# Context key/value projection split over two partition halves, and rebalancing of the feed-forward tail: per-token scale arithmetic and final normalisation slots

A Trainium2 kernel in raw Bass, reviewed for correctness before it was run.

## The reference

~~~python
import numpy as np
import jax
import jax.numpy as jnp
def _softmax(x, axis=-1):
    return jax.nn.softmax(x, axis=axis)
def _gelu(x):
    return jax.nn.gelu(x, approximate=True)
def _silu(x):
    return jax.nn.silu(x)
def _sigmoid(x):
    return jax.nn.sigmoid(x)
def _layernorm(x, axis=-1, eps=1e-05):
    m = jnp.mean(x, axis=axis, keepdims=True)
    v = jnp.var(x, axis=axis, keepdims=True)
    return (x - m) / jnp.sqrt(v + eps)
def _scatter_add(tgt, idx, src, axis=0):
    return tgt.at[idx].add(src)
def _segment_sum(src, seg, n):
    return jax.ops.segment_sum(src, seg, n)
kernel_name = 'mk_decoder_postln_d1_seqx_r8_c48b53'
def setup_inputs(seed: int=0):
    np.random.seed(seed)
    _w = jnp.asarray
    def _rec_inputs():
        import jax
        import jax.numpy as jnp
        _rk = jax.random.key(seed)
        x = -0.0003929 + 0.9999 * jax.random.normal(jax.random.fold_in(_rk, 1), (64, 64, 256), jnp.float32)
        _lenS = 64 - jax.random.randint(jax.random.fold_in(_rk, 7), (64,), 0, max(1, 64 // 4) + 1, jnp.int32)
        _lenS2 = 64 - jax.random.randint(jax.random.fold_in(_rk, 8), (64,), 0, max(1, 64 // 4) + 1, jnp.int32)
        _ctx_2048P = jax.random.normal(jax.random.fold_in(_rk, 11), (64, 16, 256), jnp.float32)
        _ctx_2048c = jax.random.dirichlet(jax.random.fold_in(_rk, 511), 0.3 * jnp.ones((16,), jnp.float32), (64, 64))
        _ctx_2048t = jnp.einsum('bsk,bkd->bsd', _ctx_2048c, _ctx_2048P)
        _ctx_2048t = _ctx_2048t * jax.lax.rsqrt(jnp.mean(jnp.square(_ctx_2048t)) + 1e-12) * 0.953939
        ctx_2048 = -1.39393e-06 + 0.999914 * (_ctx_2048t + 0.3 * jax.random.normal(jax.random.fold_in(_rk, 611), (64, 64, 256), jnp.float32))
        itok_BxS_0_1023 = jax.random.randint(jax.random.fold_in(_rk, 12), (64, 64), 0, 128, jnp.int32)
        return (x, ctx_2048, itok_BxS_0_1023)
    x, ctx_2048, itok_BxS_0_1023 = _rec_inputs()
    def _L0_attn_setup():
        import jax, jax.numpy as jnp
        import numpy as np
        import math
        N_HEAD = 16
        N_EMBD = 256
        HEAD_DIM = 128
        N_LAYER = 24
        EPS = 1e-05
        def _get_alibi_slopes(n_heads):
            def pow2(n):
                start = 2 ** (-2 ** (-(math.log2(n) - 3)))
                return [start * start ** i for i in range(n)]
            if math.log2(n_heads).is_integer():
                return pow2(n_heads)
            c = 2 ** math.floor(math.log2(n_heads))
            s = pow2(c)
            extra = _get_alibi_slopes(2 * c)
            return s + extra[0::2][:n_heads - c]
        ALIBI_SLOPES = jnp.asarray(np.array(_get_alibi_slopes(N_HEAD), dtype=np.float32))
        def rmsnorm(x, w, eps=EPS):
            xf = x.astype(jnp.float32)
            out = xf * jax.lax.rsqrt(jnp.mean(xf * xf, axis=-1, keepdims=True) + eps)
            return (out * w.astype(jnp.float32)).astype(x.dtype)
        key = jax.random.key(seed)
        ks = jax.random.split(key, 8)
        B, T, C, H, D = (2, 256, N_EMBD, N_HEAD, HEAD_DIM)
        sc = 1.0 / math.sqrt(C)
        proj_std = 0.5 / math.sqrt(C) / math.sqrt(N_LAYER)
        return {'x': jax.random.normal(ks[0], (B, T, C), jnp.float32), 'Wq': jax.random.normal(ks[1], (C, H * D), jnp.float32) * sc, 'Wk': jax.random.normal(ks[2], (C, H * D), jnp.float32) * sc, 'Wv': jax.random.normal(ks[3], (C, H * D), jnp.float32) * sc, 'Wproj': jax.random.normal(ks[4], (H * D, C), jnp.float32) * proj_std, 'q_rms_w': jnp.ones((D,), jnp.float32), 'k_rms_w': jnp.ones((D,), jnp.float32), 'subln_w': jnp.ones((D,), jnp.float32)}
    _L0_attn_all = _L0_attn_setup()
    _L0_attn_in = {k: v for k, v in _L0_attn_all.items() if k in ('Wq', 'Wk', 'Wv', 'Wproj', 'q_rms_w', 'k_rms_w', 'subln_w')}
    del _L0_attn_all
    def _L0_xattn_setup():
        import jax, jax.numpy as jnp
        import numpy as np
        B, Lq, Lk = (2, 512, 128)
        Q_DIM, KV_DIM = (256, 256)
        H, HD = (16, 128)
        KVC, QC, R = (64, 96, 64)
        LOOKBACK = 8
        NEG = -1e+30
        def _rope(x, L):
            half = x.shape[-1] // 2
            inv_freq = 1.0 / 10000.0 ** (jnp.arange(half, dtype=jnp.float32) / half)
            ang = jnp.arange(L, dtype=jnp.float32)[:, None] * inv_freq
            cos, sin = (jnp.cos(ang), jnp.sin(ang))
            x1, x2 = (x[..., :half], x[..., half:])
            return jnp.concatenate([x1 * cos - x2 * sin, x1 * sin + x2 * cos], axis=-1)
        key = jax.random.key(seed)
        ks = jax.random.split(key, 11)
        def w(k, shape, fan_in):
            return jax.random.normal(k, shape, jnp.float32) / np.sqrt(fan_in).astype(np.float32)
        return {'q': jax.random.normal(ks[0], (B, Lq, Q_DIM), jnp.float32), 'kv': jax.random.normal(ks[1], (B, Lk, KV_DIM), jnp.float32), 'seg_id': jnp.sort(jax.random.randint(ks[2], (B, Lq), 0, Lk), axis=-1), 'W_kvc': w(ks[3], (KV_DIM, KVC), KV_DIM), 'W_dq': w(ks[4], (Q_DIM, QC), Q_DIM), 'W_uq': w(ks[5], (QC, H * HD), QC), 'W_qr': w(ks[6], (QC, H * R), QC), 'W_uk': w(ks[7], (KVC, H * HD), KVC), 'W_kr': w(ks[8], (KVC, R), KVC), 'W_uv': w(ks[9], (KVC, H * HD), KVC), 'W_o': w(ks[10], (H * HD, Q_DIM), H * HD)}
    _L0_xattn_all = _L0_xattn_setup()
    _L0_xattn_in = {k: v for k, v in _L0_xattn_all.items() if k in ('W_kvc', 'W_dq', 'W_uq', 'W_qr', 'W_uk', 'W_kr', 'W_uv', 'W_o')}
    del _L0_xattn_all
    def _L0_ffn_setup():
        import jax, jax.numpy as jnp
        import numpy as np
        EPS = 1e-05
        def _quant_weight(w):
            scale = jnp.mean(jnp.abs(w)) + EPS
            wq = jnp.clip(jnp.round(w / scale), -1.0, 1.0) * scale
            return w + jax.lax.stop_gradient(wq - w)
        def _quant_act(x):
            scale = jnp.maximum(jnp.max(jnp.abs(x), axis=-1, keepdims=True), EPS) / 127.0
            xq = jnp.clip(jnp.round(x / scale), -128.0, 127.0) * scale
            return x + jax.lax.stop_gradient(xq - x)
        def bitlinear(x, w):
            return jnp.einsum('bsi,oi->bso', _quant_act(x), _quant_weight(w))
        key = jax.random.key(seed)
        k1, k2, k3, k4 = jax.random.split(key, 4)
        d_model, d_ff = (256, 1024)
        B, S = (4, 256)
        x = jax.random.normal(k1, (B, S, d_model), dtype=jnp.float32)
        w_gate = jax.random.normal(k2, (d_ff, d_model), dtype=jnp.float32) * 0.02
        w_up = jax.random.normal(k3, (d_ff, d_model), dtype=jnp.float32) * 0.02
        w_down = jax.random.normal(k4, (d_model, d_ff), dtype=jnp.float32) * 0.02
        return {'x': x, 'w_gate': w_gate, 'w_up': w_up, 'w_down': w_down}
    _L0_ffn_all = _L0_ffn_setup()
    _L0_ffn_in = {k: v for k, v in _L0_ffn_all.items() if k in ('w_gate', 'w_up', 'w_down')}
    del _L0_ffn_all
    return {'x': x, 'ctx_2048': ctx_2048, 'itok_BxS_0_1023': itok_BxS_0_1023, 'L0_attn_Wq': _L0_attn_in['Wq'], 'L0_attn_Wk': _L0_attn_in['Wk'], 'L0_attn_Wv': _L0_attn_in['Wv'], 'L0_attn_Wproj': _L0_attn_in['Wproj'], 'L0_attn_q_rms_w': _L0_attn_in['q_rms_w'], 'L0_attn_k_rms_w': _L0_attn_in['k_rms_w'], 'L0_attn_subln_w': _L0_attn_in['subln_w'], 'L0_xattn_W_kvc': _L0_xattn_in['W_kvc'], 'L0_xattn_W_dq': _L0_xattn_in['W_dq'], 'L0_xattn_W_uq': _L0_xattn_in['W_uq'], 'L0_xattn_W_qr': _L0_xattn_in['W_qr'], 'L0_xattn_W_uk': _L0_xattn_in['W_uk'], 'L0_xattn_W_kr': _L0_xattn_in['W_kr'], 'L0_xattn_W_uv': _L0_xattn_in['W_uv'], 'L0_xattn_W_o': _L0_xattn_in['W_o'], 'L0_ffn_w_gate': _L0_ffn_in['w_gate'], 'L0_ffn_w_up': _L0_ffn_in['w_up'], 'L0_ffn_w_down': _L0_ffn_in['w_down']}
def reference(x, ctx_2048, itok_BxS_0_1023, L0_attn_Wq, L0_attn_Wk, L0_attn_Wv, L0_attn_Wproj, L0_attn_q_rms_w, L0_attn_k_rms_w, L0_attn_subln_w, L0_xattn_W_kvc, L0_xattn_W_dq, L0_xattn_W_uq, L0_xattn_W_qr, L0_xattn_W_uk, L0_xattn_W_kr, L0_xattn_W_uv, L0_xattn_W_o, L0_ffn_w_gate, L0_ffn_w_up, L0_ffn_w_down):
    import jax
    import jax.numpy as jnp
    def _L0_attn_ref(x, Wq, Wk, Wv, Wproj, q_rms_w, k_rms_w, subln_w):
        import jax, jax.numpy as jnp
        import numpy as np
        import math
        N_HEAD = 16
        N_EMBD = 256
        HEAD_DIM = 128
        N_LAYER = 24
        EPS = 1e-05
        def _get_alibi_slopes(n_heads):
            def pow2(n):
                start = 2 ** (-2 ** (-(math.log2(n) - 3)))
                return [start * start ** i for i in range(n)]
            if math.log2(n_heads).is_integer():
                return pow2(n_heads)
            c = 2 ** math.floor(math.log2(n_heads))
            s = pow2(c)
            extra = _get_alibi_slopes(2 * c)
            return s + extra[0::2][:n_heads - c]
        ALIBI_SLOPES = jnp.asarray(np.array(_get_alibi_slopes(N_HEAD), dtype=np.float32))
        def rmsnorm(x, w, eps=EPS):
            xf = x.astype(jnp.float32)
            out = xf * jax.lax.rsqrt(jnp.mean(xf * xf, axis=-1, keepdims=True) + eps)
            return (out * w.astype(jnp.float32)).astype(x.dtype)
        B, T, C = x.shape
        H, D = (N_HEAD, HEAD_DIM)
        q = (x @ Wq).reshape(B, T, H, D)
        k = (x @ Wk).reshape(B, T, H, D)
        v = (x @ Wv).reshape(B, T, H, D)
        q = rmsnorm(q, q_rms_w)
        k = rmsnorm(k, k_rms_w)
        idx = jnp.arange(T)
        dist = jnp.maximum(idx[:, None] - idx[None, :], 0).astype(jnp.float32)
        bias = -dist[None, :, :] * ALIBI_SLOPES[:, None, None]
        causal = idx[:, None] >= idx[None, :]
        scale = 1.0 / math.sqrt(D)
        scores = jnp.einsum('bthd,bshd->bhts', q, k) * scale + bias[None]
        scores = jnp.where(causal[None, None], scores, -jnp.inf)
        attn = jax.nn.softmax(scores, axis=-1)
        y = jnp.einsum('bhts,bshd->bhtd', attn, v)
        y = rmsnorm(y, subln_w)
        y = y.transpose(0, 2, 1, 3).reshape(B, T, H * D)
        return y @ Wproj
    def _L0_xattn_ref(q, kv, seg_id, W_kvc, W_dq, W_uq, W_qr, W_uk, W_kr, W_uv, W_o):
        import jax, jax.numpy as jnp
        import numpy as np
        B, Lq, Lk = (2, 512, 128)
        Q_DIM, KV_DIM = (256, 256)
        H, HD = (16, 128)
        KVC, QC, R = (64, 96, 64)
        LOOKBACK = 8
        NEG = -1e+30
        def _rope(x, L):
            half = x.shape[-1] // 2
            inv_freq = 1.0 / 10000.0 ** (jnp.arange(half, dtype=jnp.float32) / half)
            ang = jnp.arange(L, dtype=jnp.float32)[:, None] * inv_freq
            cos, sin = (jnp.cos(ang), jnp.sin(ang))
            x1, x2 = (x[..., :half], x[..., half:])
            return jnp.concatenate([x1 * cos - x2 * sin, x1 * sin + x2 * cos], axis=-1)
        b, lq, _ = q.shape
        lk = kv.shape[1]
        kv_c = kv @ W_kvc
        q_c = q @ W_dq
        q_nope = (q_c @ W_uq).reshape(b, lq, H, HD).transpose(0, 2, 1, 3)
        q_rope = (q_c @ W_qr).reshape(b, lq, H, R).transpose(0, 2, 1, 3)
        k_nope = (kv_c @ W_uk).reshape(b, lk, H, HD)
        v = (kv_c @ W_uv).reshape(b, lk, H, HD)
        k_rope = kv_c @ W_kr
        q_rope = _rope(q_rope, lq)
        k_rope = _rope(k_rope, lk)
        scale = 1.0 / np.sqrt(HD + R).astype(np.float32)
        scores = (jnp.einsum('bhqd,bkhd->bhqk', q_nope, k_nope) + jnp.einsum('bhqr,bkr->bhqk', q_rope, k_rope)) * scale
        k_ids = jnp.arange(lk)[None, None, :]
        qs = seg_id[:, :, None]
        good = (k_ids <= qs) & (k_ids >= qs - LOOKBACK)
        scores = jnp.where(good[:, None, :, :], scores, NEG)
        attn = jax.nn.softmax(scores, axis=-1)
        out = jnp.einsum('bhqk,bkhd->bqhd', attn, v).reshape(b, lq, H * HD)
        return out @ W_o
    def _L0_ffn_ref(x, w_gate, w_up, w_down):
        import jax, jax.numpy as jnp
        import numpy as np
        EPS = 1e-05
        def _quant_weight(w):
            scale = jnp.mean(jnp.abs(w)) + EPS
            wq = jnp.clip(jnp.round(w / scale), -1.0, 1.0) * scale
            return w + jax.lax.stop_gradient(wq - w)
        def _quant_act(x):
            scale = jnp.maximum(jnp.max(jnp.abs(x), axis=-1, keepdims=True), EPS) / 127.0
            xq = jnp.clip(jnp.round(x / scale), -128.0, 127.0) * scale
            return x + jax.lax.stop_gradient(xq - x)
        def bitlinear(x, w):
            return jnp.einsum('bsi,oi->bso', _quant_act(x), _quant_weight(w))
        gate = jax.nn.sigmoid(bitlinear(x, w_gate))
        up = bitlinear(x, w_up)
        h = gate * up
        return bitlinear(h, w_down)
    x = _layernorm(x + _L0_attn_ref(x, L0_attn_Wq, L0_attn_Wk, L0_attn_Wv, L0_attn_Wproj, L0_attn_q_rms_w, L0_attn_k_rms_w, L0_attn_subln_w), axis=-1)
    x = _layernorm(x + _L0_xattn_ref(x, ctx_2048, itok_BxS_0_1023, L0_xattn_W_kvc, L0_xattn_W_dq, L0_xattn_W_uq, L0_xattn_W_qr, L0_xattn_W_uk, L0_xattn_W_kr, L0_xattn_W_uv, L0_xattn_W_o), axis=-1)
    x = _layernorm(x + _L0_ffn_ref(x, L0_ffn_w_gate, L0_ffn_w_up, L0_ffn_w_down), axis=-1)
    return x
_drawn_inputs = setup_inputs
def setup_inputs(seed=0):
    import zlib
    import numpy as np
    out = dict(_drawn_inputs(seed))
    spreads = {'L0_attn_q_rms_w': (1.0, 0.2),
     'L0_attn_k_rms_w': (1.0, 0.2),
     'L0_attn_subln_w': (1.0, 0.2)}
    factors = {'L0_ffn_w_gate': 8.0}
    for name, (base, spread) in spreads.items():
        noise = np.random.default_rng([zlib.crc32(name.encode()), seed]).standard_normal(out[name].shape)
        drawn = base * np.exp(spread * noise) if base else spread * noise
        out[name] = jnp.asarray(drawn.astype(out[name].dtype))
    for name, factor in factors.items():
        out[name] = (out[name] * factor).astype(out[name].dtype)
    return out
~~~

## The kernel before

This version passed the check below.

Parts that the change does not touch are left out, as marked.

~~~python
import concourse.bass as bass
from concourse import mybir
from concourse.alu_op_type import AluOpType as ALU
from contextlib import ExitStack
F32 = mybir.dt.float32
BF16 = mybir.dt.bfloat16
F16 = mybir.dt.float16
I32 = mybir.dt.int32
ACT = mybir.ActivationFunctionType
AX = mybir.AxisListType.X
P = 128
B, T, C = 64, 64, 256
TOK = B * T
H, D = 16, 128
CC = C // P
TILE = 512
NT = TOK // TILE
PB = TILE // P
HT = TILE // 2
NB = TOK // P
BT = TILE // T
KVC, QC, R = 64, 96, 64
HP = H // 2
DFF = 1024
FC = DFF // P
EPS = 1e-5
SCALE = (D + R) ** -0.5
NEG = -1e30
EXP_LN = "natural_log_exp_and_others"
LOOKBACK = 8
WCOLS = 3 * CC * D + C
MAGIC = 12582912.0
MAGIC16 = 1536.0
PASSES = ((0, 0), (0, 1), (1, 0))
# ... lines 35 to 56 left out
def build(nc, a, out):
    ctx = ExitStack()
    with ctx:
        def sem(name):
            return ctx.enter_context(nc.semaphore(name))
        def sb(name, shape, dt, where=ctx):
            return where.enter_context(nc.sbuf_tensor(name, shape, dt))
        X = sb("X", [P, NB, C], F32)
# ... lines 65 to 75 left out
def self_attention(nc, a, X, norm, ident, eps_col, late, sem, sb, part):
    xT = sb("xT", [P, 2, CC, TOK], BF16)
    W = sb("W", [P, 2, 2, WCOLS], BF16)
# ... lines 79 to 96 left out
    def ps(name, n=TILE):
        return part.enter_context(nc.psum_tensor(name, [P, n], F32))
# ... lines 99 to 112 left out
    MASK_AT = NT - 1
    LOW_AT = 20
    W_AT = (4, 5)
    WP = WCOLS // len(W_AT)
    HL = 8
    STEPS = HL * NT
# ... lines 119 to 123 left out
    with nc.Block() as block:
        @block.sync
        def _(sp):
# ... lines 127 to 129 left out
            def load_w(h):
                sp.dma_start(w_stage[:, :], a["wqkvp"][h * P:(h + 1) * P, :] if isinstance(h, int)
                             else a["wqkvp"][bass.ds(h * P, P), :]).then_inc(s_wld, 16)
            load_x(0)
            load_w(0)
# ... lines 135 to 147 left out
            for dst, src, signal in late["loads"]:
                sp.dma_start(dst, src).then_inc(signal, 16)
            csrc = a["ctxT"].rearrange("(c p) t -> p c t", p=P)
            for i in range(2):
# ... lines 152 to 157 left out
        def _(pe):
            def project(dst, i, parity, tok):
                last = None
                for c in range(CC):
# ... lines 162 to 171 left out
            def slot(g, j, n, has):
# ... lines 173 to 223 left out
                if has(1):
                    s = (j - 1) % 2
                    wait(pe, s_ql, n)
                    wait(pe, s_kl, n)
                    wait(pe, s_ve, n + 1 if has(0) else n)
                    wait(pe, s_bias, n - 1)
                    q_parts, k_parts = (high_of(q, s), ql[:, s, :]), (kh[:, s, :], kl[:, s, :])
# ... lines 231 to 257 left out
        def _(act):
            def high_x(i):
                act.wait_ge(s_xld[i % 2], 16 * (i // 2 + 1))
                nc.scalar.activation(xT[:, 0, :, i * TILE:(i + 1) * TILE], x_stage[:, i % 2], ACT.Copy).then_inc(s_xhi, 1)
            def high_w(h, parity, part_):
                cols = slice(part_ * WP, (part_ + 1) * WP)
                if part_ == 0:
                    wait(act, s_wsc, h + 1)
                nc.scalar.activation(W[:, parity, 0, cols], w_stage[:, cols], ACT.Copy).then_inc(s_whi, 1)
            def slot(g, j, n, has):
                if has(3):
# ... lines 269 to 272 left out
                    wait(act, s_proj, n - 3)
                    nc.scalar.activation(y[:, :].rearrange("d (m e n) -> d m e n", m=PB // 2, e=2), by_pair, ACT.Copy).then_inc(s_ye, 1)
                if has(0):
                    wait(act, s_q, n + 1)
# ... lines 277 to 288 left out
                if has(0):
# ... lines 290 to 292 left out
                    wait(act, s_s, n - 1)
                    nc.scalar.activation(q[:, j % 2, :], qkssP[:, :], ACT.Copy).then_inc(s_qe, 1)
                if has(1) or has(3):
                    cols = slice(0 if has(1) else PB, 2 * PB if has(3) else PB)
                    wait(act, s_mean, n)
                    wait(act, s_bias, n - 1 if has(2) else n - 2)
                    wait(act, s_acc, n - 3)
                    nc.scalar.activation(r[:, cols], mean_sq[:, cols], ACT.Ln).then_inc(s_rln, 1)
                    wait(act, s_rln, n)
                    nc.scalar.activation(r[:, cols], r[:, cols], ACT.Exp, scale=-0.5).then_inc(s_r, 1)
                if has(2):
                    wait(act, s_pt, n - 1)
                    wait(act, s_y, n - 2)
                    nc.scalar.activation(pth[:, :], pyP[:, 0:HT], ACT.Copy).then_inc(s_pte, 1)
                if has(0):
                    wait(act, s_s, n - 1)
                    nc.scalar.activation(kh[:, j % 2, :], kP[:, :], ACT.Copy, scale=qkw[:, 3:4]).then_inc(s_ke, 1)
                    wait(act, s_kss, n + 1)
                    wait(act, s_srk, n - 1)
                    nc.scalar.activation(rk[:, j % 2, :], qkssP[:, 0:HT], ACT.Ln, bias=eps_col[:, :], scale=1.0 / D).then_inc(s_kln, 1)
                    wait(act, s_kln, n + 1)
                    nc.scalar.activation(rk[:, j % 2, :], rk[:, j % 2, :], ACT.Exp, scale=-0.5).then_inc(s_rk, 1)
# ... lines 315 to 326 left out
        def _(dve):
# ... lines 328 to 354 left out
            def slot(g, j, n, has):
                if has(2):
# ... lines 357 to 360 left out
                    wait(dve, s_rk, n - 1)
                    nc.vector.tensor_tensor(svP[:, 0:HT], svP[:, 0:HT], rk[:, j % 2, :], ALU.mult).then_inc(s_srk, 1)
                    wait(dve, s_srk, n - 1)
                    wait(dve, s_r, n - 1)
# ... lines 365 to 368 left out
                    wait(dve, s_bias, n - 1)
                    nc.vector.tensor_reduce(ntop[:, :], scores[:, :, :], AX, ALU.max, negate=True).then_inc(s_top, 1)
                if has(4):
                    jj = (j - 4) % NT
# ... lines 373 to 385 left out
                if has(2):
                    wait(dve, s_exp, n - 1)
                    wait(dve, s_mean, n - 1)
                    nc.vector.scalar_tensor_tensor(eps_qy[:, j % 2, PB:2 * PB], total[:, :], EPS, total[:, :], ALU.mult, ALU.mult).then_inc(s_eps, 1)
                if has(0):
                    wait(dve, s_v, n + 1)
# ... lines 392 to 406 left out
                if has(2):
                    wait(dve, s_pte, n - 1)
                    wait(dve, s_y, n - 2)
                    nc.vector.tensor_tensor(ptl[:, :], pyP[:, 0:HT], pth[:, :], ALU.subtract).then_inc(s_ptl, 1)
                if has(0):
                    s = j % 2
# ... lines 413 to 427 left out
            nc.vector.memset(eps_qy[:, :, :], EPS)
            nc.vector.memset(eps_col[:, :], EPS).then_inc(s_init, 1)
            low_x(0)
            dve.wait_ge(s_const, 4 * 16)
# ... lines 432 to 438 left out
        def _(pool):
            def low_part(dst, src):
                return nc.gpsimd.tensor_tensor(dst[:, :], src[:, :], high(src, slice(None), 0, TILE), ALU.subtract)
            def low_w(h, parity, part_):
# ... lines 443 to 483 left out
class Norm:
# ... lines 485 to 492 left out
    def moments(self, dve):
        nc, stats, mean, gap, var = self.nc, self.stats, self.mean, self.gap, self.var
        dve.wait_ge(self.s_stats, NB)
        nc.vector.tensor_tensor(mean[:, :], stats[:, :, 1], stats[:, :, 4], ALU.add).then_inc(self.s_small, 1)
        nc.vector.tensor_tensor(gap[:, :], stats[:, :, 1], stats[:, :, 4], ALU.subtract).then_inc(self.s_small, 1)
# ... lines 498 to 542 left out
def start_cross(nc, a, norm, ident, late, sem, own, kept):
# ... lines 544 to 548 left out
    def ps(name, n=TILE):
        return own.enter_context(nc.psum_tensor(name, [P, n], F32))
# ... lines 551 to 556 left out
    GA, GB = TILE // (2 * KVC), TILE // C
# ... lines 558 to 565 left out
    with nc.Block() as block:
# ... lines 567 to 571 left out
        def _(pe):
            def fold(k):
                kind, i = folds[k]
                wait(pe, s_flo, k - 1)
                for f in range(2 * (GA if kind == "A" else GB)):
# ... lines 577 to 579 left out
                    else:
                        h, rows = 2 * GB * i + f, KVC * (f % 2)
                        last = nc.tensor.matmul(foldP[k % 2][rows:rows + KVC, f // 2 * C:(f // 2 + 1) * C], uvT[:, h, :], wo[:, h, :], start=True, stop=True)
                last.then_inc(s_fold, 1)
            pe.wait_ge(late["s_weights"], late["weights"])
            kv_product(nc, kvP, late, 0).then_inc(s_kv, 1)
            fold(0)
            fold(1)
            pe.wait_ge(s_kf, 1)
            nc.tensor.matmul(krP[:, :], wkr[:, :], kf[0:KVC, 0, :], start=True, stop=True).then_inc(s_kr, 1)
            for b in range(PB):
                last = nc.tensor.transpose(tkP[:, b * KVC:(b + 1) * KVC], kf[0:KVC, 0, b * P:(b + 1) * P], ident[0:KVC, 0:KVC])
            last.then_inc(s_tk, 1)
            fold(2)
            pe.wait_ge(s_norm, 1)
            for c in range(CC):
                for b in range(PB):
                    last = nc.tensor.transpose(xtP[c][:, b * P:(b + 1) * P], X[:, b, c * P:(c + 1) * P], ident[:, :])
                last.then_inc(s_xt, 1)
            fold(3)
            pe.wait_ge(s_xl, CC)
            qc_product(nc, qcP, late, xf, xl).then_inc(s_qc, 1)
            fold(4)
            fold(5)
        @block.scalar
        def _(act):
            def fold_high(k):
                act.wait_ge(s_fold, k + 1)
                nc.scalar.activation(fold_dst(k, 0), fold_src(k), ACT.Copy).then_inc(s_fhi, 1)
            nc.scalar.preload_act_table_set(EXP_LN)
            nc.scalar.activation(kept["identb"][:, :], ident[:, :], ACT.Copy)
            nc.scalar.activation(kept["identh"][:, :], ident[:, :], ACT.Copy)
            norm.roots(act)
            act.wait_ge(s_kv, 1)
            nc.scalar.activation(kf[0:KVC, 0, :], kvP[0:KVC, :], ACT.Copy).then_inc(s_kf, 1)
            act.wait_ge(s_zero, 1)
            fold_high(0)
            fold_high(1)
            act.wait_ge(s_tk, 1)
            tk = tkP[:, 0:PB * KVC].rearrange("p (b k) -> p b k", b=PB)
            nc.scalar.activation(KVf[0:T, 0, :, 0:KVC], tk[0:T], ACT.Copy)
            nc.scalar.activation(KVf[T:P, 0, :, KVC:P], tk[T:P], ACT.Copy).then_inc(s_KV, 1)
            for c in range(CC):
                act.wait_ge(s_xt, c + 1)
                nc.scalar.activation(xf[:, c, :], xtP[c][:, :], ACT.Copy).then_inc(s_xf, 1)
            fold_high(2)
            fold_high(3)
            act.wait_ge(s_qc, 1)
            nc.scalar.activation(qcf[0:QC, 0, :], qcP[0:QC, :], ACT.Copy).then_inc(s_qcf, 1)
            fold_high(4)
            fold_high(5)
            act.wait_ge(norm.s_shift, 1)
            for b in range(PB, 2 * PB):
                norm.by_scalar(b)
        @block.vector
        def _(dve):
            def fold_low(k):
                dve.wait_ge(s_fhi, k + 1)
                nc.vector.tensor_tensor(fold_dst(k, 1), fold_src(k), fold_dst(k, 0), ALU.subtract).then_inc(s_flo, 1)
# ... lines 639 to 653 left out
            dve.wait_ge(s_turn, 1)
            nc.vector.tensor_tensor(kf[R:P, 0, :], turned[0:R, :], moved[0:R, :], ALU.add).then_inc(s_kadd, 1)
            for k in range(3, len(folds)):
                fold_low(k)
        @block.gpsimd
        def _(pool):
            nc.gpsimd.memset(WQ[QC:P].rearrange("p z g n -> p (z g n)").bitcast(F32), 0.0).then_inc(s_zero, 1)
            pool.wait_ge(s_zero, 1)
            nc.gpsimd.memset(KVf[0:T, :, :, KVC:P], 0.0).then_inc(s_zero, 1)
            pool.wait_ge(s_zero, 2)
            nc.gpsimd.memset(KVf[T:P, :, :, 0:KVC], 0.0).then_inc(s_zero, 1)
            pool.wait_ge(s_zero, 3)
            nc.gpsimd.memset(qcf[QC:P], 0.0).then_inc(s_zero, 1)
            pool.wait_ge(s_zero, 4)
            pool.wait_ge(s_KV, 1)
            low_of(nc.gpsimd, KVl[:, 0], KVf[:, 0].rearrange("p b n -> p (b n)"))
            for c in range(CC):
                pool.wait_ge(s_xf, c + 1)
                low_of(nc.gpsimd, xl[:, c, :], xf[:, c, :]).then_inc(s_xl, 1)
            pool.wait_ge(s_kadd, 1)
            low_of(nc.gpsimd, kl[:, 0, :], kf[:, 0, :])
            pool.wait_ge(s_qcf, 1)
            low_of(nc.gpsimd, qcl[:, 0, :], qcf[:, 0, :])
            pool.wait_ge(s_flo, len(folds))
def high_part(ap):
    return ap.bitcast(BF16)[:, 1::2]
def low_of(eng, dst, src):
    return eng.tensor_tensor(dst, src, high_part(src), ALU.subtract)
def kv_product(nc, dst, late, tile):
    last = None
    for c in range(CC):
        w, x = (high_part(late["kvf"][:, c, :]), late["kvl"][:, c, :]), (high_part(late["x_stage"][:, tile % 2, c, :]), late["low_ctx"][:, c, :])
        for i, (u, z) in enumerate(PASSES):
            last = nc.tensor.matmul(dst[0:KVC, :], w[u], x[z], start=(c == 0 and i == 0), stop=(c == CC - 1 and i == 2))
    return last
def qc_product(nc, dst, late, xf, xl):
    last = None
    for c in range(CC):
        w, x = (high_part(late["dqf"][:, c, :]), late["dql"][:, c, :]), (high_part(xf[:, c, :]), xl[:, c, :])
        for i, (u, z) in enumerate(PASSES):
            last = nc.tensor.matmul(dst[0:QC, :], w[u], x[z], start=(c == 0 and i == 0), stop=(c == CC - 1 and i == 2))
    return last
def cross_attention(nc, a, X, norm, ident, late, ffn, sem, sb, part):
    kept = {"WQ": sb("WQ", [P, 2, HP, P], BF16), "WB": sb("WB", [P, 2, HP, C], BF16),
            "qcf": sb("qcf", [P, 2, TILE], F32), "qcl": sb("qcl", [P, 2, TILE], BF16),
            "kf": sb("kf", [P, 2, TILE], F32), "kl": sb("kl", [P, 2, TILE], BF16),
            "KVf": sb("KVf", [P, 2, PB, P], F32), "KVl": sb("KVl", [P, 2, TILE], BF16),
            "xf": sb("xf", [P, CC, TILE], F32), "xl": sb("xl", [P, CC, TILE], BF16),
            "turned_k": sb("turned_k", [P, TILE], F32), "moved_k": sb("moved_k", [R, TILE], F32),
            "identb": sb("identb", [P, P], BF16), "ones": sb("onesf", [P, P], F32), "magic": ffn["magic"], "identh": ffn["identh"]}
    WQ, WB, qcf, qcl, kf, kl, KVf, KVl, xf, xl, turned_k, moved_k, identb = (kept[n] for n in (
        "WQ", "WB", "qcf", "qcl", "kf", "kl", "KVf", "KVl", "xf", "xl", "turned_k", "moved_k", "identb"))
    with ExitStack() as own:
        start_cross(nc, a, norm, ident, late, sem, own, kept)
    tabs, mask, qr, qrl, stage, low_ctx, wkr = (late[n] for n in ("tabs", "mask", "qr", "qrl", "x_stage", "low_ctx", "wkr"))
    xqT, xsc, wsc = ffn["xqT"], ffn["xsc"], ffn["wsc"]
    qh = sb("qh", [P, 3, BT, 2, T], F32)
    qhl = sb("qhl", [P, 3, BT * 2 * T], BF16)
# ... lines 712 to 714 left out
    ntop, total, inv = sb("x_ntop", [P, BT], F32), sb("x_total", [P, BT], F32), sb("x_inv", [P, BT], F32)
    oA, oB = sb("oA", [P, 2, 2, HT], F32), sb("oB", [P, 2, TILE], F32)
    spare = late["uqT"][:, :, :].rearrange("p h n -> p (h n)")
    xs = spare[:, 0:PB * C].rearrange("p (b c) -> p b c", b=PB)
    oBl = spare[:, PB * C:PB * C + TILE].bitcast(BF16).rearrange("p (s n) -> p s n", s=2)
    stats2, shift2 = sb("ln2_stats", [P, NB, 6], F32), sb("ln2_shift", [P, NB], F32)
    s_shift2 = sem("q_shift")
    moments, rstd2, xinv = sb("ln2_moments", [P, NB, 2], F32), sb("ln2_rstd", [P, NB], F32), sb("xinv", [P, NB], F32)
    winv = sb("winv", [P, 3], F32)
    def ps(name, n=TILE):
        return part.enter_context(nc.psum_tensor(name, [P, n], F32))
# ... lines 726 to 738 left out
    N = NT * HP
    S_AT, NORM_AT, T_AT, PTL_AT, PV_AT, PROJ_AT = 3, 4, 5, 6, 7, 9
    LAST = N + 2 * HP + 3
    WEIGHTS_AT = N
# ... lines 743 to 749 left out
    STEPS = [step(n)[0] for n in range(LAST)]
# ... lines 751 to 756 left out
    with nc.Block() as block:
        @block.sync
        def _(sp):
# ... lines 760 to 762 left out
            def ffn_weights(k, name):
                cols = CC * DFF
                src = a[name].rearrange("(c p) n -> p c n", p=P)
                dst = late["okv"][:, k * cols:(k + 1) * cols].rearrange("p (c n) -> p c n", n=src.shape[2])
                sp.dma_start(dst, src).then_inc(late["s_ffn"], 16)
            load_ctx(2)
            for n in range(LAST):
# ... lines 770 to 775 left out
                if has(n, PV_AT):
# ... lines 777 to 779 left out
                    for par in range(2):
                        for i in range(2):
                            sp.dma_start(oB[i * KVC:(i + 1) * KVC, m % 2, par * HT:(par + 1) * HT],
                                         oA[par * KVC:(par + 1) * KVC, m % 2, i, :]).then_inc(s_ot[m % 2], 16)
                if step(n)[0] == "kr":
                    wait(sp, s_kturn, turns_before(n + 1))
# ... lines 786 to 793 left out
        def _(pe):
            def other(n):
                kind, c, tile = step(n)
                if kind is None:
                    return
                wait(pe, s_oe, min(max(n - PV_AT + 1, 0), N))
                wait(pe, s_out, outs_before(n))
                wait(pe, s_kturn, turns_before(n))
# ... lines 802 to 821 left out
            for n in range(LAST):
# ... lines 823 to 858 left out
                if has(n, PV_AT):
# ... lines 860 to 866 left out
                    for b in range(PB):
                        v_parts = high_part(KVf[:, tile % 2, b, :]), KVl[:, tile % 2, b * P:(b + 1) * P]
                        for i, (u, z) in enumerate(PASSES):
                            last = nc.tensor.matmul(oP[:, b * P:(b + 1) * P], v_parts[u], (pth, ptl)[z][:, m % 2, b * P:(b + 1) * P],
                                                    start=(i == 0), stop=(i == 2))
                    last.then_inc(s_o, 1)
# ... lines 873 to 878 left out
                    for b in range(PB):
                        o_parts = high_part(oB[:, m % 2, b * P:(b + 1) * P]), oBl[:, m % 2, b * P:(b + 1) * P]
                        for i, (u, z) in enumerate(PASSES):
                            last = nc.tensor.matmul(projP[:, b * C:(b + 1) * C], o_parts[u], WB[:, z, g], start=(g == 0 and b % 2 == 0 and i == 0),
                                                    stop=(g == HP - 1 and b % 2 == 1 and i == 2))
                    last.then_inc(s_proj, 1)
                other(n)
                if n == WEIGHTS_AT + 3:
                    wait(pe, late["s_abs"], 3)
                    wait(pe, s_lat, N)
                    nc.tensor.matmul(latP[:, 0:3], kept["ones"][:, :], late["w_sums"][:, :], start=True, stop=True).then_inc(s_sum, 1)
        @block.scalar
        def _(act):
            def copy_out(n):
                kind, c, tile = step(n)
                if kind in (None, "kr"):
                    return
                wait(act, s_step, steps_before(n + 1))
                if kind == "xq":
                    last = nc.scalar.activation(xqT[:, c, tile * TILE:(tile + 1) * TILE], oP[:, :], ACT.Copy, bias=-MAGIC)
                elif kind == "xt":
                    last = nc.scalar.activation(xf[:, c, :], oP[:, :], ACT.Copy)
                elif kind == "kv":
                    wait(act, s_s, HP * (tile - 1))
                    last = nc.scalar.activation(kf[0:KVC, tile % 2, :], oP[0:KVC, :], ACT.Copy)
                elif kind == "qc":
                    last = nc.scalar.activation(qcf[0:QC, tile % 2, :], oP[0:QC, :], ACT.Copy)
                else:
                    wait(act, s_o, HP * (tile - 1))
                    tk = oP[:, 0:PB * KVC].rearrange("p (b k) -> p b k", b=PB)
                    nc.scalar.activation(KVf[0:T, tile % 2, :, 0:KVC], tk[0:T], ACT.Copy)
                    last = nc.scalar.activation(KVf[T:P, tile % 2, :, KVC:P], tk[T:P], ACT.Copy)
                last.then_inc(s_out, 1)
            LN1_BLOCKS = {0: (0,), 1: (1,), 2: (2,), 3: (3,)}
            for n in range(LAST):
                j, g = divmod(n, HP)
                if has(n, S_AT):
                    m = n - S_AT
                    wait(act, s_top, m + 1)
                    wait(act, s_inv, m)
                    wait(act, s_pt, m - 2)
                    for b in range(BT):
                        at_ = b % PB * 2 + b // PB
                        last = nc.scalar.activation(probs[:, m % 3, b % PB, b // PB, :], sP[:, b * T:(b + 1) * T], ACT.Exp,
                                                    bias=ntop[:, b:b + 1], accum_out=total[:, at_:at_ + 1])
                    last.then_inc(s_exp, 1)
                if has(n, PV_AT):
                    m = n - PV_AT
                    wait(act, s_o, m + 1)
                    wait(act, s_ot[m % 2], 64 * (m // 2))
                    nc.scalar.activation(oA[:, m % 2].rearrange("p i (b t) -> p b i t", b=PB), oP[:, :].rearrange("p (b i t) -> p b i t", b=PB, i=2),
                                         ACT.Copy).then_inc(s_oe, 1)
                u = j - 2
                if g == 4 and 0 <= u < NT:
                    own = slice(u * PB, (u + 1) * PB)
                    wait(act, s_mom, NB // NT * (u + 1))
                    nc.scalar.activation(rstd2[:, own], moments[:, own, 1], ACT.Ln, bias=norm.eps_col[:, :]).then_inc(s_ln, 1)
                    wait(act, s_ln, u + 1)
                    nc.scalar.activation(rstd2[:, own], rstd2[:, own], ACT.Exp, scale=-0.5).then_inc(s_root, 1)
                if has(n, T_AT):
                    m = n - T_AT
                    wait(act, s_pt, m + 1)
                    wait(act, s_o, m - 1)
                    nc.scalar.activation(pth[:, m % 2, :], ptP[:, :], ACT.Copy).then_inc(s_pth, 1)
                if has(n, 0):
                    wait(act, s_latP, n + 1)
# ... lines 945 to 974 left out
        def _(dve):
            def by_token(ap):
                return ap.rearrange("p (b t) -> p b t", b=BT)
            for n in range(LAST):
# ... lines 979 to 989 left out
                if has(n, S_AT):
                    m = n - S_AT
                    wait(dve, s_s, m + 1)
                    wait(dve, s_exp, m)
                    nc.vector.tensor_reduce(ntop[:, :], by_token(sP[:, :]), AX, ALU.max, negate=True).then_inc(s_top, 1)
                u = j - 2
                if g == 1 and 0 <= u < NT:
# ... lines 997 to 1023 left out
                if kind == "qc":
                    wait(dve, s_kmoved, 16 * tile)
                    wait(dve, s_kturn, tile)
                    wait(dve, s_s, HP * (tile - 1))
                    nc.vector.tensor_tensor(kf[R:P, tile % 2, :], turned_k[0:R, :], moved_k[0:R, :], ALU.add).then_inc(s_kadd, 1)
                if 0 <= u < NT:
                    own = slice(u * PB, (u + 1) * PB)
# ... lines 1031 to 1040 left out
                    if g == 7:
                        wait(dve, s_ln2, u + 1)
                        nc.vector.tensor_reduce(xsc[:, own], X[:, own, :], AX, ALU.max, apply_absolute_value=True).then_inc(s_max, 1)
                        wait(dve, s_max, u + 1)
                        nc.vector.tensor_scalar(xsc[:, own], xsc[:, own], EPS, 1.0 / 127.0, ALU.max, ALU.mult).then_inc(s_sc, 1)
                        wait(dve, s_sc, u + 1)
                        nc.vector.reciprocal(xinv[:, own], xsc[:, own]).then_inc(s_xinv, 1)
                k = n - WEIGHTS_AT
                cols = CC * DFF
                if k == 4:
                    wait(dve, s_sum, 1)
                    nc.vector.tensor_scalar(wsc[:, :], latP[:, 0:3], 1.0 / (C * DFF), EPS, ALU.mult, ALU.add).then_inc(s_wsc, 1)
                    wait(dve, s_wsc, 1)
                    nc.vector.reciprocal(winv[:, :], wsc[:, :]).then_inc(s_winv, 1)
                if 5 <= k < 8:
                    w = late["okv"][:, (k - 5) * cols:(k - 4) * cols]
                    wait(dve, s_wm, k - 4)
                    nc.vector.tensor_scalar(w, w, MAGIC, 1.0, ALU.subtract, ALU.min).then_inc(s_wr, 1)
                    wait(dve, s_wr, k - 4)
                    nc.vector.tensor_scalar(ffn["flat"][k - 5], w, -1.0, None, ALU.max)
# ... lines 1061 to 1063 left out
        def _(pool):
            for n in range(LAST):
# ... lines 1066 to 1077 left out
                if g == 0 and 0 <= u < NT:
                    wait(pool, s_xinv, u + 1)
                    wait(pool, s_step, steps_before(HP * (u + 2) + 3) if u >= 1 else 0)
                    for b in range(PB):
                        i = u * PB + b
                        last = nc.gpsimd.tensor_scalar(xs[:, b, :], X[:, i, :], xinv[:, i:i + 1], MAGIC, ALU.mult, ALU.add)
                    last.then_inc(s_xs, 1)
                if g == 1 and 1 <= j < NT:
                    wait(pool, s_kadd, j)
                    wait(pool, s_s, HP * (j - 1))
                    low_of(nc.gpsimd, kl[:, j % 2, :], kf[:, j % 2, :]).then_inc(s_kl, 1)
                if g == 4 and 1 <= j < NT:
                    wait(pool, s_out, outs_before(HP * j))
                    wait(pool, s_o, HP * (j - 1))
                    low_of(nc.gpsimd, KVl[:, j % 2], KVf[:, j % 2].rearrange("p b n -> p (b n)")).then_inc(s_KVl, 1)
                if g in (1, 2) and t < NT:
                    wait(pool, s_ctx[t % 2], 16 * (t // 2 + 1))
                    wait(pool, s_step, steps_before(HP * (t - 2) + 4) if t >= 2 else 0)
                    low_of(nc.gpsimd, low_ctx[:, g - 1, :], stage[:, t % 2, g - 1, :]).then_inc(s_low_ctx, 1)
                if g in (3, 5) and t < NT:
                    c = g // 5
                    wait(pool, s_out, outs_before(n))
                    wait(pool, s_step, steps_before(HP * (t - 2) + 7) if t >= 2 else 0)
                    low_of(nc.gpsimd, xl[:, c, :], xf[:, c, :]).then_inc(s_xl, 1)
                if g == 7 and t < NT:
# ... lines 1103 to 1116 left out
def feed_forward(nc, X, ffn, out, sem, sb, part):
# ... lines 1118 to 1124 left out
    gP, uP = (part.enter_context(nc.psum_tensor(n, [P, DFF], F32)) for n in ("gP", "uP"))
    tP = [part.enter_context(nc.psum_tensor(n, [P, DFF], F16)) for n in ("hmP0", "hmP1")]
    dP = [part.enter_context(nc.psum_tensor(n, [P, TILE], F32)) for n in ("dP0", "dP1")]
# ... lines 1128 to 1131 left out
    GROUP = 4
    groups = [slice(i, i + GROUP) for i in range(0, NB - GROUP, GROUP)] + [slice(NB - GROUP, NB - 1), slice(NB - 1, NB)]
    NG, MAIN, LATE = len(groups), NB - GROUP, NB - 3
# ... lines 1135 to 1141 left out
    with nc.Block() as block:
        @block.tensor
        def _(pe):
            def slot(n, has):
# ... lines 1146 to 1153 left out
                if has(3):
                    e = n - 3
                    wait(pe, s_te, e + 1)
                    wait(pe, s_ds, min(e - 1, LATE))
                    wait(pe, s_y, e - 1 if e - 2 >= LATE else 0)
                    for f in range(FC):
                        last = nc.tensor.matmul(dP[e % 2][:, 0:C], hqT[:, e % 2, f * P:(f + 1) * P], wd[:, f, :], start=(f == 0), stop=(f == FC - 1))
# ... lines 1161 to 1163 left out
                    wait(pe, s_hm, e + 1)
                    wait(pe, s_te, e - 1)
                    for f in range(FC):
                        last = nc.tensor.transpose(tP[e % 2][:, f * P:(f + 1) * P], hm[:, e % 2, f * P:(f + 1) * P], ffn["identh"][:, :])
                    last.then_inc(s_t, 1)
            blocks(slot, 3)
        @block.scalar
        def _(act):
            def slot(n, has):
                if has(0):
                    wait(act, s_g, n + 1)
                    wait(act, s_h, n - 1)
                    nc.scalar.activation(sig[:, n % 2, :], gP[:, :], ACT.Sigmoid, scale=gsc[:, n:n + 1]).then_inc(s_sig, 1)
                if has(3) and n - 3 < LATE:
                    e = n - 3
                    wait(act, s_dn, e + 1)
                    wait(act, s_dsc, e + 1)
                    wait(act, s_y, e - 1)
                    nc.scalar.activation(ds[:, e % 2, :], dP[e % 2][:, 0:C], ACT.Copy, scale=dsc[:, e:e + 1]).then_inc(s_ds, 1)
                if has(2):
                    e = n - 2
                    wait(act, s_t, e + 1)
                    wait(act, s_dn, e - 1)
                    nc.scalar.activation(hqT[:, e % 2, :], tP[e % 2][:, :], ACT.Copy, bias=-MAGIC16).then_inc(s_te, 1)
                if has(8) and n - 8 < MAIN:
                    e = n - 8
                    x = X[:, e, :]
                    wait(act, s_shift, e // GROUP + 1)
                    nc.scalar.activation(x, x, ACT.Identity, bias=shift[:, e:e + 1], scale=rstd[:, e:e + 1]).then_inc(s_by_act, 1)
            blocks(slot, 4)
        @block.gpsimd
        def _(pool):
            def roots(m):
                own = groups[m]
                wait(pool, s_mom, own.stop)
                nc.gpsimd.tensor_scalar(rstd[:, own], moments[:, own, 1], EPS, None, ALU.add).then_inc(s_small, 1)
                wait(pool, s_small, 2 * m + 2 - max(0, m - MAIN // GROUP))
                nc.gpsimd.tensor_tensor(rstd[:, own], rstd[:, own], power[:, 0:own.stop - own.start], ALU.pow).then_inc(s_rstd, 1)
                if own.stop <= MAIN:
                    nc.gpsimd.tensor_scalar(shift[:, own], moments[:, own, 0], -1.0, None, ALU.mult).then_inc(s_small, 1)
                    wait(pool, s_small, 2 * m + 3)
                    wait(pool, s_rstd, m + 1)
                    nc.gpsimd.tensor_tensor(shift[:, own], shift[:, own], rstd[:, own], ALU.mult).then_inc(s_shift, 1)
            def slot(n, has):
                if has(3) and n - 3 < LATE:
                    e = n - 3
                    wait(pool, s_ds, e + 1)
                    x = X[:, e, :]
                    nc.gpsimd.tensor_tensor(x, ds[:, e % 2, :], x, ALU.add).then_inc(s_y, 1)
                if has(0):
                    wait(pool, s_inv, n + 1)
                    wait(pool, s_t, n - 1)
                    nc.gpsimd.tensor_scalar(hm[:, n % 2, :], hs[:, n % 2, :], hinv[:, n:n + 1], MAGIC16, ALU.mult, ALU.add).then_inc(s_hm, 1)
                    nc.gpsimd.tensor_tensor(dsc[:, n:n + 1], hsc[:, n:n + 1], wsc[:, 2:3], ALU.mult).then_inc(s_dsc, 1)
                for m in range(NG):
                    if n - 4 == groups[m].stop - 1:
                        roots(m)
            nc.gpsimd.memset(power[:, :], -0.5).then_inc(s_small, 1)
            pool.wait_ge(s_small, 1)
            blocks(slot, 4)
        @block.sync
        def _(sp):
            dst = out.rearrange("(n p) c -> p n c", p=P)
            for own in groups:
                if own.stop <= MAIN:
                    sp.wait_ge(s_by_act, own.stop)
                else:
                    sp.wait_ge(s_normed, own.stop - MAIN)
                sp.dma_start(dst[:, own, :], X[:, own, :]).then_inc(s_out, 16)
            sp.wait_ge(s_out, 16 * NG)
        @block.vector
        def _(dve):
            def slot(n, has):
                if has(0):
                    wait(dve, s_sig, n + 1)
                    wait(dve, s_u, n + 1)
                    wait(dve, s_hm, n - 1)
                    nc.vector.scalar_tensor_tensor(hs[:, n % 2, :], uP[:, :], usc[:, n:n + 1], sig[:, n % 2, :],
                                                   ALU.mult, ALU.mult).then_inc(s_h, 1)
                    wait(dve, s_h, n + 1)
                    nc.vector.tensor_reduce(hsc[:, n:n + 1], hs[:, n % 2, :], AX, ALU.max, apply_absolute_value=True).then_inc(s_max, 1)
                    wait(dve, s_max, n + 1)
                    nc.vector.tensor_scalar(hsc[:, n:n + 1], hsc[:, n:n + 1], EPS, 1.0 / 127.0, ALU.max, ALU.mult).then_inc(s_sc, 1)
                    wait(dve, s_sc, n + 1)
                    nc.vector.reciprocal(hinv[:, n:n + 1], hsc[:, n:n + 1]).then_inc(s_inv, 1)
                if has(3):
                    e = n - 3
                    if e >= LATE:
                        x = X[:, e, :]
                        wait(dve, s_dn, e + 1)
                        wait(dve, s_dsc, e + 1)
                        wait(dve, s_y, e)
                        nc.vector.scalar_tensor_tensor(x, dP[e % 2][:, 0:C], dsc[:, e:e + 1], x, ALU.mult, ALU.add).then_inc(s_y, 1)
                    wait(dve, s_y, e + 1)
                    nc.vector.bn_stats(stats[:, e, :], X[:, e, :]).then_inc(s_stats, 1)
                    wait(dve, s_stats, e + 1)
                    nc.vector.bn_aggr(moments[:, e, :], stats[:, e, :]).then_inc(s_mom, 1)
            blocks(slot, 3)
            for m in (NG - 2, NG - 1):
                own = groups[m]
                dve.wait_ge(s_rstd, m + 1)
                for i in range(own.start, own.stop):
                    x = X[:, i, :]
                    nc.vector.tensor_scalar(x, x, moments[:, i, 0:1], rstd[:, i:i + 1], ALU.subtract, ALU.mult).then_inc(s_normed, 1)
def constants():
    import numpy as np
    dist = (np.arange(P)[:, None] % T) - np.arange(T)[None, :]
    slopes = np.array([2.0 ** (-8.0 * (h + 1) / H) for h in range(H)])
    bias = np.where(dist[:, None, :] >= 0, -dist[:, None, :] * slopes[None, :, None], NEG).reshape(P, H * T)
    half = R // 2
    freq = 1.0 / 10000.0 ** (np.arange(half) / half)
    ang = (np.arange(T)[:, None] * freq).T
    cos, sin = np.concatenate([np.cos(ang)] * 2), np.concatenate([-np.sin(ang), np.sin(ang)])
    cos, sin = (t.reshape(2, half, T).transpose(1, 0, 2).reshape(R, T) for t in (cos, sin))
    rope = np.concatenate([np.tile(cos * SCALE, (2, 1)), np.tile(-sin * SCALE, (2, 1)), np.concatenate([cos, sin])], axis=1)
    keys = np.tile(np.arange(T) + LOOKBACK / 2, (P, 1))
    return {"ident": np.eye(P, dtype=np.float32), "bias": bias.astype(np.float32),
            "rope": rope.astype(np.float32), "keys": keys.astype(np.float32)}
def kernel(**inputs):
# ... lines 1283 to 1305 left out
    a = {n: nc.dram_tensor("in_" + n, v.shape, mybir.dt.from_np(v.dtype), kind="ExternalInput").ap() for n, v in arrays.items()}
    out = nc.dram_tensor("out", (TOK, C), F32, kind="ExternalOutput").ap()
# ... lines 1308 to 1311 left out
~~~

## The change

The context projection has only 64 output rows, so each 512-token tile is computed as two 256-column halves on the lower and upper 64 PSUM partitions, and a helper, `kv_copy`, joins them again on evacuation. In the feed-forward part, the clamp and the 127 scaling of the activation scale move from the vector engine to the pool engine, which leaves the vector engine a shorter chain between the reduction and the reciprocal. The scalar engine applies most final normalisations two slots later, so it waits less on the pool engine's roots. The last group keeps its earlier slot so that the tail does not grow.

~~~diff
--- before.py
+++ after.py
@@ -610,9 +610,9 @@
             nc.scalar.activation(kept["identb"][:, :], ident[:, :], ACT.Copy)
             nc.scalar.activation(kept["identh"][:, :], ident[:, :], ACT.Copy)
             norm.roots(act)
             act.wait_ge(s_kv, 1)
-            nc.scalar.activation(kf[0:KVC, 0, :], kvP[0:KVC, :], ACT.Copy).then_inc(s_kf, 1)
+            kv_copy(nc, kf[:, 0, :], kvP).then_inc(s_kf, 1)
             act.wait_ge(s_zero, 1)
             fold_high(0)
             fold_high(1)
             act.wait_ge(s_tk, 1)
@@ -683,9 +683,15 @@
     last = None
     for c in range(CC):
         w, x = (high_part(late["kvf"][:, c, :]), late["kvl"][:, c, :]), (high_part(late["x_stage"][:, tile % 2, c, :]), late["low_ctx"][:, c, :])
         for i, (u, z) in enumerate(PASSES):
-            last = nc.tensor.matmul(dst[0:KVC, :], w[u], x[z], start=(c == 0 and i == 0), stop=(c == CC - 1 and i == 2))
+            for half in range(2):
+                last = nc.tensor.matmul(dst[half * KVC:(half + 1) * KVC, 0:HT], w[u], x[z][:, half * HT:(half + 1) * HT],
+                                        start=(c == 0 and i == 0), stop=(c == CC - 1 and i == 2))
+    return last
+def kv_copy(nc, dst, src):
+    for half in range(2):
+        last = nc.scalar.activation(dst[0:KVC, half * HT:(half + 1) * HT], src[half * KVC:(half + 1) * KVC, 0:HT], ACT.Copy)
     return last
 def qc_product(nc, dst, late, xf, xl):
     last = None
     for c in range(CC):
@@ -899,9 +905,9 @@
                 elif kind == "xt":
                     last = nc.scalar.activation(xf[:, c, :], oP[:, :], ACT.Copy)
                 elif kind == "kv":
                     wait(act, s_s, HP * (tile - 1))
-                    last = nc.scalar.activation(kf[0:KVC, tile % 2, :], oP[0:KVC, :], ACT.Copy)
+                    last = kv_copy(nc, kf[:, tile % 2, :], oP)
                 elif kind == "qc":
                     last = nc.scalar.activation(qcf[0:QC, tile % 2, :], oP[0:QC, :], ACT.Copy)
                 else:
                     wait(act, s_o, HP * (tile - 1))
@@ -1184,13 +1190,13 @@
                     e = n - 2
                     wait(act, s_t, e + 1)
                     wait(act, s_dn, e - 1)
                     nc.scalar.activation(hqT[:, e % 2, :], tP[e % 2][:, :], ACT.Copy, bias=-MAGIC16).then_inc(s_te, 1)
-                if has(8) and n - 8 < MAIN:
-                    e = n - 8
+                for e in NORMED[n]:
                     x = X[:, e, :]
                     wait(act, s_shift, e // GROUP + 1)
                     nc.scalar.activation(x, x, ACT.Identity, bias=shift[:, e:e + 1], scale=rstd[:, e:e + 1]).then_inc(s_by_act, 1)
+            NORMED = [[e for e in range(MAIN) if e + (10 if e < MAIN - GROUP else 8) == n] for n in range(NB + 4)]
             blocks(slot, 4)
         @block.gpsimd
         def _(pool):
             def roots(m):
@@ -1211,10 +1217,14 @@
                     x = X[:, e, :]
                     nc.gpsimd.tensor_tensor(x, ds[:, e % 2, :], x, ALU.add).then_inc(s_y, 1)
                 if has(0):
                     wait(pool, s_inv, n + 1)
+                    nc.gpsimd.tensor_scalar(hinv[:, n:n + 1], hinv[:, n:n + 1], 1.0 / EPS, 127.0, ALU.min, ALU.mult).then_inc(s_sc, 1)
+                    wait(pool, s_sc, 2 * n + 1)
                     wait(pool, s_t, n - 1)
                     nc.gpsimd.tensor_scalar(hm[:, n % 2, :], hs[:, n % 2, :], hinv[:, n:n + 1], MAGIC16, ALU.mult, ALU.add).then_inc(s_hm, 1)
+                    nc.gpsimd.tensor_scalar(hsc[:, n:n + 1], hsc[:, n:n + 1], EPS, 1.0 / 127.0, ALU.max, ALU.mult).then_inc(s_sc, 1)
+                    wait(pool, s_sc, 2 * n + 2)
                     nc.gpsimd.tensor_tensor(dsc[:, n:n + 1], hsc[:, n:n + 1], wsc[:, 2:3], ALU.mult).then_inc(s_dsc, 1)
                 for m in range(NG):
                     if n - 4 == groups[m].stop - 1:
                         roots(m)
@@ -1242,10 +1252,8 @@
                                                    ALU.mult, ALU.mult).then_inc(s_h, 1)
                     wait(dve, s_h, n + 1)
                     nc.vector.tensor_reduce(hsc[:, n:n + 1], hs[:, n % 2, :], AX, ALU.max, apply_absolute_value=True).then_inc(s_max, 1)
                     wait(dve, s_max, n + 1)
-                    nc.vector.tensor_scalar(hsc[:, n:n + 1], hsc[:, n:n + 1], EPS, 1.0 / 127.0, ALU.max, ALU.mult).then_inc(s_sc, 1)
-                    wait(dve, s_sc, n + 1)
                     nc.vector.reciprocal(hinv[:, n:n + 1], hsc[:, n:n + 1]).then_inc(s_inv, 1)
                 if has(3):
                     e = n - 3
                     if e >= LATE:
~~~

## The check

The check is the build for the chip, then a run in the instruction-level simulator with its race detector on. The run must end, and the outputs must be finite and agree with the reference within bounds. The ways it can end:

A. it passes
B. a data race: two accesses to the same memory (SBUF, PSUM or DRAM) that nothing orders, a PSUM bank conflict among them
C. a semaphore race: a wait that different increments can meet, or an increment or clear that is not ordered with a wait and can change what the wait sees
D. deadlock or hang: instructions wait on each other for ever, whether the build finds the cycle, the simulator stops, or the run times out
E. NaN or inf turns up in an output or on the way
F. wrong values: finite, but they differ from the reference by more than the check allows
G. a read of memory that was never written or still holds another tile's data, or an access out of bounds
H. the build refuses the kernel: no space, an operand or instruction that the hardware rules do not allow, or a check of the builder such as low-precision accumulation
I. the chip stops the program with an error

## The review, before the run

**Projection halves.** Half 0 writes partitions 0–63 and half 1 writes 64–127, both in columns 0:256 of one bank. Each half has its own `start=(c == 0 and i == 0)`. The Trainium skill's PSUM page says a starting matmul clears written-bits over the bank only in the 32-partition quadrants it writes. The two interleaved groups use quadrants 0–1 and 2–3, so neither clears the other. `fold` already writes `foldP` at `rows = KVC * (f % 2)`, so this placement has passed before.

**`kv_copy`.** It reads both partition halves and fills columns 0:256 and 256:512 of `kf[0:KVC]`. The increment (`s_kf` or `s_out`) sits on the second copy. The two `KVf` copies in the same block already signal that way. `kvP` and `oP` appear as full 128-partition banks, and `oP` stays guarded by `s_oe`, `s_out` and `s_step`. Safe.

**Scale chain.**
- `hsc` is written by the DVE reduce and read by `reciprocal` after `s_max`. Pool rewrites it only after `wait(pool, s_inv, n + 1)`, so the reciprocal's read is finished.
- `hinv` is rewritten in place by pool after the same wait.
- `s_sc` now rises only on pool in the code shown, twice per slot. The waits `2 * n + 1` and `2 * n + 2` match exactly.
- `min(1/x, 1/EPS) * 127` equals `127 / max(x, EPS)` up to rounding. An infinity needs a whole row of zero `hs`, which these inputs do not give.
- `hs` and `hm` reuse is still held by `s_hm` and `s_t`.

**Normalisation schedule.** This deserves the least trust. `NB` = 32, `GROUP` = 4 and `MAIN` = 28, so `MAIN - GROUP` = 24. Blocks 0–23 run in slot e + 10 and blocks 24–27 in slot e + 8. `NORMED` has 36 entries, which covers the ACT slots, and every block from 0 to 27 appears once. The slots overlap at the seam:
- n = 31: block 21
- n = 32: blocks 22, 24
- n = 33: blocks 23, 25
- n = 34: block 26
- n = 35: block 27

The order on ACT is therefore …, 21, 22, 24, 23, 25, 26, 27. Each operation adds one to `s_by_act`, a plain count that does not say which block finished.

The sync engine uses that count as a prefix: `sp.wait_ge(s_by_act, own.stop)`, then `sp.dma_start(dst[:, own, :], X[:, own, :])`. For `slice(20, 24)` it waits for 24. After block 22 the count is 23, and block 24 makes it 24. Block 23 has not been normalised by then.

The DMA may therefore read `X[:, 20:24, :]` while ACT still has to read and write `X[:, 23, :]` in place in slot 33. ACT's next work is the `hqT` copy for block 31, with its waits on `s_t` and `s_dn`, and only then block 23. Nothing orders that write against the DMA read. The DMA increments `s_out`, on which ACT has no wait in the normalisation path, and the 25th increment of `s_by_act` comes too late for a wait of 24. If the read wins, block 23 also leaves without its final normalisation.

The old `e = n - 8` was monotonic, which made the prefix count valid. The other groups are still sound: stops 4 to 20 fall before the swap, and at 28 all 28 blocks are done.

**Liveness.** Block 24 in slot 32 waits for `s_shift` 7, produced by pool in slot 31, as before. No cycle appears. A single engine increments `s_by_act` in order, so the semaphore itself does not race; the data behind it does.

**Build.** `NORMED` is assigned before `blocks` calls `slot`, slicing the strided bf16 view is ordinary, and no new storage is allocated.

Chances: A 4%, B 87%, C 2%, D 1%, E 1%, F 3%, G 0.5%, H 1%, I 0.5%.

Forecast: B

## The result

The version failed with a data race.

~~~text
RaceCondition: Single-core race (core 0)
READ(X) without proper synchronization with prior op WRITE(X) which is Activation instruction #3014, but this READ is only synchronized with Activation instructions through #3012. The current op is SDMA packets on HWDGE queue of SP (qSPDynamicHW) engines 0,1,2,3,4,5,6,7,8,9,10,11,12,13,14,15 (#450 on engine 0).
Prior Instruction I-40769 : ACT Activation wait:S[f_shift]>=6 out=[dt.float32@X_set+5888:[[8192, 128], [1, 256]]] in=[dt.float32@X_set+5888:[[8192, 128], [1, 256]], dt.float32@ln3_shift_set+23:[[32, 128], [1, 1]], dt.float32@ln3_rstd_set+23:[[32, 128], [1, 1]], 0] func=ActivationFunctionType.Identity  update:S[f_byact]++1
Current Instruction I-41169 :  SP DMACopy wait:S[f_byact]>=24 out=[dt.float32@out_set+655360:[[256, 128], [32768, 4], [1, 256]]] in=[dt.float32@X_set+5120:[[8192, 128], [256, 4], [1, 256]]] queue=qSPDynamicHW mode=Copy oob_is_err=True cce_op=AluOpType.bypass single_packet=False ant_dge_precooked=True  update:S[f_out]+=16
~~~

## The repair

A later version passed the same check. Against the failing version:

~~~diff
--- before.py
+++ after.py
@@ -1189,19 +1189,19 @@
                 if has(2):
                     e = n - 2
                     wait(act, s_t, e + 1)
                     wait(act, s_dn, e - 1)
                     nc.scalar.activation(hqT[:, e % 2, :], tP[e % 2][:, :], ACT.Copy, bias=-MAGIC16).then_inc(s_te, 1)
                 for e in NORMED[n]:
                     x = X[:, e, :]
                     wait(act, s_shift, e // GROUP + 1)
                     nc.scalar.activation(x, x, ACT.Identity, bias=shift[:, e:e + 1], scale=rstd[:, e:e + 1]).then_inc(s_by_act, 1)
-            NORMED = [[e for e in range(MAIN) if e + (10 if e < MAIN - GROUP else 8) == n] for n in range(NB + 4)]
+            NORMED = [[e for e in range(MAIN) if min(e + 10, NB + 3) == n] for n in range(NB + 4)]
             blocks(slot, 4)
         @block.gpsimd
         def _(pool):
             def roots(m):
                 own = groups[m]
                 wait(pool, s_mom, own.stop)
                 nc.gpsimd.tensor_scalar(rstd[:, own], moments[:, own, 1], EPS, None, ALU.add).then_inc(s_small, 1)
                 wait(pool, s_small, 2 * m + 2 - max(0, m - MAIN // GROUP))
                 nc.gpsimd.tensor_tensor(rstd[:, own], rstd[:, own], power[:, 0:own.stop - own.start], ALU.pow).then_inc(s_rstd, 1)
~~~

## Why

**The count and what it stands for.** `s_by_act` (`f_byact` in the message) counts finished final normalisations. It does not say which block finished. The sync engine treats it as a prefix: `sp.wait_ge(s_by_act, own.stop)`, then `sp.dma_start(dst[:, own, :], X[:, own, :])`. That holds only if, at each count waited for, the first `own.stop` blocks that ACT finishes are blocks 0 to `own.stop` − 1. The index order of the old `e = n - 8` gave this.

**How the order broke.** The faulty line is `NORMED = [[e for e in range(MAIN) if e + (10 if e < MAIN - GROUP else 8) == n] for n in range(NB + 4)]`. With `NB` = 32, `GROUP` = 4 and `MAIN` = 28, blocks 0 to 23 run in slot e + 10 and blocks 24 to 27 in slot e + 8. The slot number falls from 33 for block 23 to 32 for block 24. ACT therefore runs …, 21, 22, 24, 23, 25, 26, 27. Block 24 makes the 24th increment and block 23 makes the 25th.

**How the message comes about.**
- The DMA waits for `S[f_byact]>=24` and reads from `X_set+5120`. 5120 / 256 = 20, so it is the store of blocks 20 to 23.
- The unordered write is at `X_set+5888`. 5888 / 256 = 23, so it is block 23. Its wait `S[f_shift]>=6` agrees, since 23 // 4 + 1 = 6.
- The DMA is "only synchronized with Activation instructions through #3012", while the write is #3014. By the code, block 24 is the last activation of slot 32. Slot 33 then issues the `hqT` copy for block 31 and after it block 23. That fits #3012, #3013 and #3014, with `has(2)` read as a plain range test because its definition is left out.

The wait is met two activations before block 23 is normalised in place, so nothing orders that write against the read.

**Only one store is hit.** The stores with stops 4 to 20 wait on counts reached before the swap. The store with stop 28 waits for all 28 increments. The last two stores wait on `s_normed` instead.

**The repair.** Its single changed line replaces the test with `min(e + 10, NB + 3) == n`. `NB + 3` is 35, so blocks 0 to 25 run in slot e + 10 and blocks 26 and 27 also run in slot 35. The slot number never falls as e rises, and inside a slot the list keeps the order of `range(MAIN)`. The k-th increment is again the one for block k − 1, so a count of 24 proves that blocks 0 to 23 are done. This is a cure: the wait and the DMA are unchanged, and the count again means what the wait takes it to mean. The cost is that blocks 24 to 26 run one or two slots later: for blocks 24 to 27, slots 34, 35, 35, 35 in place of 32, 33, 34, 35 give delays of 2, 2, 1 and 0 slots.

**Unrelated lines.** The split of `kv_product`, `kv_copy`, and the move of the clamp and the 127 factor to the pool engine are kept unchanged in the later version that passed. They are not part of the fault.

**Not settled.** The run stopped at the race, so it shows no output values. Whether the simulator's DMA would have read block 23 before or after its normalisation is not known.

## On a chip

The fault could do harm on a chip: the store of blocks 20 to 23 may read block 23 of `X` before or while ACT normalises it, so part of the output could leave without its last layernorm step and nothing in the kernel would report it. This rests on the code, where nothing orders the two, and on the Trainium skill's page "Trainium Architecture — The Big Picture", which says engines run in parallel, synchronise only through semaphores, and that unsynchronised access to the same memory is a real hazard. How often the DMA would win was not run.

## The review in hindsight

The review was right, and named the buffer, the block and the wait that the tool later printed. The deciding step was to list the slots of `NORMED` with numbers at the seam between the two offsets, which gave "…, 21, 22, 24, 23, 25, 26, 27".

It then asked what the consumer takes the count to mean: "a plain count that does not say which block finished". Setting this beside `sp.wait_ge(s_by_act, own.stop)` showed that the 24th increment belongs to block 24 while the store reads block 23.

It also separated the semaphore from the data: one engine increments `s_by_act` in order, so the fault is a data race and not a semaphore race. Its clearing of the projection halves and of the scale chain agrees with the passing repair, which keeps both. No real flaw shows.

## What to carry to other kernels

When a semaphore counts finished items and a consumer reads the count as "items 0 to k − 1 are done", the first k items that the producer finishes must be items 0 to k − 1 at every count k that is waited for. After any change that delays some items by a different amount than others, write out the producer's order across the boundary between the two delays. Totals that still match at the end, and each item appearing exactly once, do not show that the prefixes are right. Check that the slot never falls as the index rises, and check the order of the items inside one slot as well.
